# A change to a kernel

A Trainium2 kernel in raw Bass. Each change is traced through the code before it is run; then its result is given, and at the end why.

## The inputs

From the reference program:

~~~python
kernel_name = 'mk_gnn_preln_d1_gnn_r8_a7d820'
~~~

The reference program's inputs, by name, type and shape:

~~~text
x: float32 [18750, 64]
src: int32 [318750]
dst: int32 [318750]
edge_weight1: float32 [318750, 1]
L0_gnn_nbW0: float32 [64, 64]
L0_gnn_nbb0: float32 [64]
L0_gnn_selfW0: float32 [64, 64]
L0_gnn_selfb0: float32 [64]
L0_gnn_attW0: float32 [128, 1]
L0_gnn_attb0: float32 [1]
L0_gnn_nbW1: float32 [64, 64]
L0_gnn_nbb1: float32 [64]
L0_gnn_selfW1: float32 [64, 64]
L0_gnn_selfb1: float32 [64]
L0_gnn_attW1: float32 [128, 1]
L0_gnn_attb1: float32 [1]
~~~

## The kernel

This version passes the check below. Parts that the changes do not touch are left out, as marked.

~~~python
import concourse.bass as bass
from concourse import mybir
from contextlib import ExitStack
N, D, E = 18750, 64, 318750
P = 128
HI = -(-N // P)
NP = P * HI
CH = 8
SE = CH * P
RJ = 3
RP = -(-E // (SE * RJ))
NS = RP * RJ
# ... lines 13 to 16 left out
NC = NS * CH
# ... lines 18 to 24 left out
PIECES = 7
# ... lines 26 to 33 left out
CT = 2 * CH
T = NS // 2
ST = CT * P
HB = HI + 1
HS = HI + 2
RECS = 7
# ... lines 40 to 44 left out
TR = ST + GAP
# ... lines 46 to 52 left out
def build(nc, x, src, dst, noise, params, out):
# ... lines 54 to 66 left out
    start_d = nc.dram_tensor("start_d", (T, HB), f32).ap()
# ... lines 68 to 70 left out
    with ctx:
        def sb(name, shape, dt):
            return ctx.enter_context(nc.sbuf_tensor(name, shape, dt))
        def sem(name):
            return ctx.enter_context(nc.semaphore(name))
        cur = sb("cur", [P, HI * D], f32)
        work = sb("work", [P, HI * D], f32)
# ... lines 78 to 84 left out
        iota_all = sb("iota", [P, HS], f32)
# ... lines 86 to 90 left out
        bias = [sb(f"bias{L}", [P, 1], f32) for L in range(2)]
# ... lines 92 to 108 left out
        psG = ctx.enter_context(nc.psum_tensor("psG", [P, 6, 512], f32))
# ... lines 110 to 118 left out
        widx = sb("widx", [P, WG, HB], i32)
        window_row = sb("window_row", [P, 2, WG], f32)
        ids = sb("ids", [P, 2, WG * WIN], i16)
        summed = sb("summed", [P, 2, D], f32)
        iota = iota_all[:, 0:HI]
        lo_bc, row_bc = bcast[:, 0:2, :], bcast[:, 2:4, :]
        def edges_f32(slot):
            return edge[:, slot * NC:(slot + 2) * NC].bitcast(f32)
        hif, rowf, ga, logit, gb, chif, coli = (edges_f32(s) for s in (0, 2, 4, 6, 9, 11, 13))
        coli = coli.bitcast(i32)
        lof = edge[:, 8 * NC:9 * NC]
        rec_unsorted = edge[:, 0:7 * NC].rearrange("p (m c) -> p m c", m=RECS)
        key = edge[:, 7 * NC:8 * NC]
        rec = edge[:, 8 * NC:15 * NC].rearrange("p (m c) -> p m c", m=RECS)
        row_unsorted, col_unsorted, noise_unsorted = (edges_f32(s) for s in (8, 10, 12))
        def words(first, count):
            return work[:, first:first + count]
        flat_merge = merge[:, :, :, :].rearrange("p a k n -> p (a k n)")
        merge_bf = flat_merge.bitcast(bf16)
        iota_key = merge_bf[:, 0:HS * CT].rearrange("p (n k) -> p n k", k=CT)
# ... lines 139 to 145 stand in the diff
        alike_before = words(4944, 256).bitcast(bf16).rearrange("p (u k m) -> p u k m", u=2, k=CT)
        lane_slot = words(5200, 32).bitcast(bf16).rearrange("p (s n) -> p s n", s=2)
        picked, dup = words(5232, 32), words(5264, 32)
        position = words(5296, 32).bitcast(i32)
        lane_slot_int = words(5328, 64).bitcast(i32).rearrange("p (s n) -> p s n", s=2)
        start_row = work[0:1, 5392:5392 + 2 * HB].rearrange("p (h n) -> p h n", h=2)
        keyf = words(HI * D - NC, NC)
        temps = [words(i * NC, NC) for i in range(3)]
        spread_rec = bcast[:, :, :].rearrange("p a e -> p (a e)")[:, 0:2 * RECS * CT * CT].bitcast(bf16).rearrange("p (h m j k) -> p h m j k", h=2, m=RECS, j=CT)
        picks = [t.bitcast(bf16).rearrange("p (k n) -> p k n", k=CT) for t in (scratch[:, 0:CT * HB // 2], words(5700, CT * HB // 2))]
        ends = scratch[0:1, 1200:1200 + 2 * NS].rearrange("p (m t u) -> p m t u", m=2, u=2)
        base_row = scratch[0:1, 1200 + 2 * NS:1200 + 2 * NS + T]
        base_wide = scratch[0:1, 0:2 * T].rearrange("p (m t) -> p m t", m=2)
        starts = scratch[:, 1300:1300 + WG * HB].rearrange("p (g b) -> p g b", g=WG)
        runs = scratch[:, 1300 + WG * HB:1300 + 2 * WG * HB].rearrange("p (g b) -> p g b", g=WG)
        TB = (TBLOCKS + 1) * P
        turned = [flat_merge.bitcast(u16)[:, 0:TB], scratch[:, 0:TB // 2].bitcast(u16), bcast[:, :, :].rearrange("p a e -> p (a e)")[:, 0:TB],
                  words(3 * NC, TB // 2).bitcast(u16)]
        window_one_hot = scratch[:, 0:SE].bitcast(bf16).rearrange("p (h n) -> p h n", h=2)
        dist = scratch[:, SE:SE + SE // 2].bitcast(bf16)
        junk = [t.rearrange("p (k n) -> p k n", k=CH) for t in (flat_merge[:, 0:CH * HI], scratch[:, 0:CH * HI])]
# ... lines 167 to 181 left out
        col_one_hots = scratch[:, 0:2 * ST // 2].bitcast(bf16).rearrange("p (h e) -> p h e", h=2)
        scaled = flat_merge[:, 0:2 * CT * D].rearrange("p (h j d) -> p h j d", h=2, j=CT)
# ... lines 184 to 199 left out
        dve_step, dve_to_act, act_to_dve = sem("dve_step"), sem("dve_to_act"), sem("act_to_dve")
# ... lines 201 to 208 left out
        hi_one_hot_ready = sem("hi_one_hot_ready")
        lo_one_hot_ready, sums_added, row_sums_ready = sem("lo_one_hot_ready"), sem("sums_added"), sem("row_sums_ready")
        y_ready, y_stored = sem("y_ready"), sem("y_stored")
        weighted_by_act, weighted_by_dve = sem("weighted_by_act"), sem("weighted_by_dve")
        dist_ready, logits_ready, sigmoid_ready, gather_index_ready, fetched_kept = (sem(n) for n in ("dist_ready", "logits_ready", "sigmoid_ready", "gather_index_ready", "fetched_kept"))
        a_fetched = [sem("a_fetched0"), sem("a_fetched1")]
        a_ready, a_stored = sem("a_ready"), sem("a_stored")
        span_ready, widest_ready, local_ready, b_ready, b_stored = (sem(n) for n in ("span_ready", "widest_ready", "local_ready", "b_ready", "b_stored"))
        near_rows_loaded, near_cols_loaded, near_b_loaded, msg_cols_loaded, y_window_loaded = ([sem(f"{n}{h}") for h in range(2)] for n in ("near_rows_loaded", "near_cols_loaded", "near_b_loaded", "msg_cols_loaded", "y_window_loaded"))
        far_cols_loaded = [sem(f"far_cols_loaded{v}") for v in range(FAR // 2)]
        far_b_loaded = [sem(f"far_b_loaded{u}") for u in range(FAR)]
        window_one_hot_ready, y_spread, y_kept = sem("window_one_hot_ready"), sem("y_spread"), sem("y_kept")
        tables_cleared = [sem("tables_cleared0"), sem("tables_cleared1")]
        msg_rows_loaded = [sem("msg_rows_loaded0"), sem("msg_rows_loaded1")]
        count_step, scatter_index_ready, merge_ready, merged, message_ready = (sem(n) for n in ("count_step", "scatter_index_ready", "merge_ready", "merged", "message_ready"))
        y_fetched = [sem("y_fetched0"), sem("y_fetched1")]
        table_added = [sem(f"table_added{k}") for k in range(CH)]
        table_loaded = [sem(f"table_loaded{k}") for k in range(4)]
# ... lines 227 to 233 stand in the diff
        gaps_cleared, x_normed = sem("gaps_cleared"), sem("x_normed")
        y_step, y3_ready = sem("y_step"), sem("y3_ready")
        residual_piece_loaded = [sem("residual_piece_loaded0"), sem("residual_piece_loaded1")]
        col_hots_ready, y_taken, scaled_ready, first_part, rest_ready, second_part, third_part = (sem(n) for n in ("col_hots_ready", "y_taken", "scaled_ready", "first_part", "rest_ready", "second_part", "third_part"))
        ids_ready, q_hots_ready, bucket_summed, bucket_reduced = (sem(n) for n in ("ids_ready", "q_hots_ready", "bucket_summed", "bucket_reduced"))
        bucket_scaled = sem("bucket_scaled")
        windows_loaded = [sem("windows_loaded0"), sem("windows_loaded1")]
        def slot(u):
            return u % GP % 2
        def lag(u):
            return 1 if u % GP == 0 else 2
        def wait(eng, semaphore, value):
            if not isinstance(value, int) or value > 0:
                eng.wait_ge(semaphore, value)
        def steps(eng, first, end, body):
            body(first)
            with eng.Fori(first + 1, end - 1) as i:
                body(i)
# ... lines 252 to 264 left out
        def _(sp):
# ... lines 266 to 272 left out
            for L, (nbW, nbb, selfW, selfb, attW, attbias) in enumerate(params):
                sp.dma_start(W[L][:, 0:D], nbW).then_inc(weights_loaded, 16)
                sp.dma_start(W[L][:, D:2 * D], selfW).then_inc(weights_loaded, 16)
                sp.dma_start(bias[L][0:D, :], nbb.rearrange("(d o) -> d o", o=1)).then_inc(weights_loaded, 16)
                sp.dma_start(bias[L][D:P, :], selfb.rearrange("(d o) -> d o", o=1)).then_inc(weights_loaded, 16)
# ... lines 278 to 280 left out
                sp.dma_start(attb[L][:, :], attbias.rearrange("(a o) -> a o", o=1).to_broadcast([P, 1])).then_inc(weights_loaded, 16)
# ... lines 282 to 291 left out
            sp.dma_start(base_all[:, :], base_d.rearrange("(o n) -> o n", o=1).to_broadcast([P, T])).then_inc(base_loaded, 16)
            sp.wait_ge(constants_ready, 9)
            gaps = msg_d.rearrange("(t r) w -> t (r w)", t=T)[:, ST * MR:TR * MR]
# ... lines 295 to 324 left out
            def spread(d, t):
                return d[bass.ds(t * SE, SE)].rearrange("(o f) -> o f", o=1).to_broadcast([P, SE])
            for L in range(2):
# ... lines 328 to 334 left out
                def load_lo(i):
                    for t, d in enumerate((rlo_d, clo_d)):
                        wait(sp, one_hot_ready[t], base + i)
                        sp.dma_start(lo_bc[:, t, :], d[bass.ds(i * SE, SE)].rearrange("(o f) -> o f", o=1).to_broadcast([P, SE])).then_inc(lo_loaded[t], 16)
                def load_cols_local(i):
                    later = not isinstance(i, int) or i > NA // FAR
                    for v, pair in enumerate(far_bc):
# ... lines 342 to 344 left out
                        sp.dma_start(pair.rearrange("p h e -> p (h e)"),
                                     crel_d[bass.ds(t * SE, 2 * SE)].rearrange("(o f) -> o f", o=1).to_broadcast([P, 2 * SE])).then_inc(far_cols_loaded[v], 16)
# ... lines 347 to 373 left out
                def load_row(i):
                    for h in range(2):
                        wait(sp, merge_ready, base + i * 2 + h - 1)
                        sp.dma_start(row_bc[:, h, :], row_d[bass.ds((i * 2 + h) * SE, SE)].rearrange("(o f) -> o f", o=1).to_broadcast([P, SE])).then_inc(msg_rows_loaded[h], 16)
# ... lines 378 to 385 left out
                def load_superstep(i):
                    for h in range(2):
                        t = i * 2 + h
                        wait(sp, col_hots_ready, L * T + t - 1)
                        sp.dma_start(bcast[:, 2 * h:2 * h + 2, :].rearrange("p a e -> p (a e)"),
                                     crel_d[bass.ds(t * ST, ST)].rearrange("(o f) -> o f", o=1).to_broadcast([P, ST])).then_inc(msg_cols_loaded[h], 16)
# ... lines 392 to 424 left out
        def _(pool):
            pool.iota(iota_all[:, :], [[1, HS]], base=0, channel_multiplier=0, allow_small_or_imprecise_dtypes=True).then_inc(constants_ready, 1)
# ... lines 427 to 437 left out
            pool.affine_select(out=earlier[:, :], in_=earlier[:, :], compare_op=ALU.is_gt, fill=0.0, base=0,
                               pattern=[[-1, P]], channel_multiplier=1).then_inc(constants_ready, 1)
            pool.iota(iota_key, [[1, HS], [0, CT]], base=0, channel_multiplier=0, allow_small_or_imprecise_dtypes=True).then_inc(constants_ready, 1)
# ... lines 441 to 448 left out
            for L in range(2):
# ... lines 450 to 457 left out
                def fetch(i, last=False):
                    for h in range(2):
# ... lines 460 to 466 left out
                        if h == 1 or not isinstance(i, int) or i > 0:
                            keep(i - 1 + h, 1 - h)
                        if not (last and h == 1):
# ... lines 470 to 488 left out
                def add_messages(t, u):
                    pool.wait_ge(message_ready, base + t + 1)
                    for k in range(CH):
                        wait(pool, table_added[k], (base + t) * 16)
                        pool.nop(nofuse=True)
                        pool.indirect_dma_start(
                            out=tab_d[L][k], out_offset=bass.IndirectOffsetOnAxis(ap=ridx[:, u, k:k + 1], axis=0),
                            in_=msg[:, u, k, :], in_offset=None, compute_op=ALU.add).then_inc(table_added[k], 16)
# ... lines 497 to 500 left out
                        pool.wait_ge(scatter_index_ready, base + t + 1)
                        wait(pool, merged, base + t - 1)
                        pool.nop(nofuse=True)
                        for k in range(CH):
                            pool.indirect_dma_start(
                                out=y_edge[:, h, k, :], out_offset=None, in_=y_d[L],
                                in_offset=bass.IndirectOffsetOnAxis(ap=cidx[:, h, k:k + 1], axis=0)).then_inc(y_fetched[h], 16)
                        add_messages(t, u)
                with pool.If(is_local):
                    for h in range(2):
                        pool.wait_ge(messages_stored[h], 8 * T * (L + 1))
                    for b in range(HI):
                        load_windows(b)
                with pool.Else():
                    pool.wait_ge(y_stored, 16 * YP * (L + 1))
                    pool.wait_ge(tables_cleared[L], 16 * CH * 8)
                    steps(pool, 0, NS // 4, body)
                    for k in range(CH):
                        pool.wait_ge(table_added[k], 16 * NS * (L + 1))
# ... lines 520 to 540 stand in the diff
                    act.wait_ge(column_turned, n + 1)
                    if g < TURNS - 1:
                        act.activation(turned[c][:, g * 4 * P:(g + 1) * 4 * P], psG[:, n % 6, 0:4 * P], ACT.Copy).then_inc(column_kept, 1)
                    else:
                        act.activation(turned[c][:, g * 4 * P:TBLOCKS * P], psG[:, n % 6, 0:(TBLOCKS % 4) * P], ACT.Copy)
                        act.activation(turned[c][0:TREST, TBLOCKS * P:TB], psG[0:TREST, n % 6, (TBLOCKS % 4) * P:(TBLOCKS % 4 + 1) * P], ACT.Copy).then_inc(column_kept, 1)
                    n += 1
            act.wait_ge(dve_to_act, 1)
            act.activation(logit[:, :], ga[:, :], ACT.Ln).then_inc(act_to_dve, 1)
            act.activation(gb[:, :], ga[:, :], ACT.Ln, bias=1.0, scale=-1.0).then_inc(act_to_dve, 1)
            def deviations(p_):
                act.wait_ge(dve_to_act, 2 + p_)
                act.activation(st[:, 1, :], st[:, 0, :], ACT.Sqrt, bias=eps[:, 0:1], scale=1.0 / D).then_inc(act_to_dve, 1)
            deviations(0)
            act.wait_ge(weights_loaded, 16 * 14)
            act.wait_ge(constants_ready, 11)
            act.wait_ge(local_ready, 1)
            is_local = act.value_load(local[0:1, 0:1], min_val=0, max_val=1)
            for L in range(2):
                base = L * NS
                def stage(p_, u):
                    n = L * NG + p_ * GP + u
                    wait(act, group_transposed, n + 1 - lag(u))
                    act.activation(x_staged[:, slot(u), :], X[L][:, bass.ds((p_ * GP + u) * (GH * D), GH * D)], ACT.Copy).then_inc(group_staged, 1)
                def transposed(p_, u):
# ... lines 566 to 568 left out
                    act.activation(hT[slot(u)], psG[0:D, slot(u), 0:GH * P], ACT.Copy).then_inc(hT_ready, 1)
                def hidden(p_, u):
# ... lines 571 to 573 left out
                    act.activation(rT[slot(u)], psG[:, 2 + slot(u), 0:GH * P], ACT.Relu, bias=bias[L][:, 0:1]).then_inc(rT_ready, 1)
                def keep_ab(p_, u):
                    g = p_ * GP + u
                    act.wait_ge(scores_ready, L * NG + g + 1)
                    act.activation(ab[:, bass.ds(g * GH, GH), :].rearrange("p h t -> p (h t)"),
                                   psG[:, 4 + slot(u), 0:2 * GH], ACT.Copy).then_inc(scores_kept, 1)
                def node_piece(p_):
                    last = isinstance(p_, int) and p_ == PIECES - 1
                    for u in range(GP):
                        if not last and u == GP - 2:
# ... lines 584 to 586 left out
                        if not (last and u >= GP - 2):
                            stage(p_, u + 2)
                        if not (last and u == GP - 1):
                            transposed(p_, u + 1)
                        hidden(p_, u)
                        if not isinstance(p_, int) or p_ * GP + u > 0:
# ... lines 593 to 599 left out
                def col_one_hot(i):
                    for h in range(2):
# ... lines 602 to 604 left out
                        act.activation(dist, row_bc[:, h, :], ACT.Abs, bias=npid[:, 0:1]).then_inc(dist_ready, 1)
                        act.wait_ge(dist_ready, L * NA + t + 1)
                        wait(act, gathered[1], base + t - 1)
                        act.activation(window_one_hot[:, h, :], dist, ACT.Relu, bias=1.0, scale=-1.0).then_inc(one_hot_ready[1], 1)
# ... lines 609 to 612 left out
                def weigh(i):
                    for h in range(2):
# ... lines 615 to 617 left out
                        for k in range(CH - 1):
                            act.activation(lo_weighted[L][:, h, k, :], lo_one_hot[L][:, h, :, k], ACT.Copy,
                                           scale=ga[:, bass.ds(t * CH + k, 1)]).then_inc(weighted_by_act, 1)
                def load_windows(i):
                    for u in range(1, FAR, 2):
                        t = i * FAR + u
                        if not isinstance(i, int) or i > NA // FAR:
# ... lines 625 to 640 left out
                def messages(t, u):
# ... lines 642 to 644 left out
                    act.activation(msg[:, u, :, :].rearrange("p k d -> p (k d)"), psG[:, u % 2, :], ACT.Copy).then_inc(message_ready, 1)
# ... lines 646 to 648 left out
                def first_bf16(i, h):
# ... lines 650 to 652 left out
                    act.activation(staged[:, h, :, 0:D], scaled[:, h, :, :], ACT.Copy).then_inc(first_part, 1)
                    act.activation(staged[:, h, :, MW:MW + 1].bitcast(u16), rowf[:, bass.ds(t * CT, CT)].unsqueeze(2), ACT.Copy)
                def second_bf16(t, h):
                    act.wait_ge(rest_ready, L * T + t + 1)
                    act.activation(staged[:, h, :, D:2 * D], scaled[:, h, :, :], ACT.Copy).then_inc(second_part, 1)
                def store_messages(t, h):
                    act.wait_ge(third_part, L * T + t + 1)
                    act.dma_start(msg_d[bass.ds(t * TR, ST), :].rearrange("(l j) w -> l (j w)", j=CT),
                                  staged[:, h, :, :].rearrange("p j w -> p (j w)")).then_inc(messages_stored[h], 16)
                def body_local(i):
                    for h in range(2):
                        t = i * 2 + h
                        first_bf16(i, h)
                        if h == 1 or not isinstance(i, int) or i > 0:
# ... lines 667 to 686 left out
        def _(dve):
            chained = [0]
            def link(ins):
                chained[0] += 1
                ins.then_inc(dve_step, 1)
                dve.wait_ge(dve_step, chained[0])
# ... lines 693 to 698 left out
            def split(a, q, r):
                link(dve.tensor_scalar(q.bitcast(i32), a, 1.0 / HI, None, ALU.mult))
                link(dve.tensor_copy(q, q.bitcast(i32)))
                link(dve.scalar_tensor_tensor(r, q, -float(HI), a, ALU.mult, ALU.add))
                link(dve.scalar_tensor_tensor(q, r, 0.0, q, ALU.is_lt, ALU.subtract))
                link(dve.scalar_tensor_tensor(q, r, float(HI), q, ALU.is_ge, ALU.subtract))
                link(dve.scalar_tensor_tensor(a, q, -float(HI), a, ALU.mult, ALU.add))
# ... lines 706 to 715 left out
            for a, d in enumerate((row_unsorted, col_unsorted, noise_unsorted)):
                dv = d.rearrange("q (p j k) -> q j k p", j=RJ, k=CH)
                for j in range(RJ):
                    for kk in range(2):
                        dve.wait_ge(chunks_transposed, n + 1)
                        dve.tensor_copy(dv[:, j, 4 * kk:4 * kk + 4, :],
                                        psG[:, n % 6, 0:4 * RP].rearrange("q (k p) -> q k p", k=4)).then_inc(transposes_kept, 1)
                        n += 1
            dve.wait_ge(transposes_kept, n)
            dve.wait_ge(ends_loaded, 16)
            link(dve.tensor_reduce(base_wide[:, 0, :], ends[:, 0, :, :], AX.X, ALU.min))
            link(dve.tensor_reduce(base_wide[:, 1, :], ends[:, 1, :, :], AX.X, ALU.max))
            link(dve.tensor_scalar(base_row, base_wide[:, 0, :], float(NP - P), None, ALU.min))
            dve.sem_inc(base_ready, 1)
            link(dve.tensor_copy(bases[:, :].rearrange("p (t u) -> p t u", u=2), base_row.unsqueeze(2).to_broadcast([1, T, 2])))
            link(dve.tensor_tensor(base_wide[:, 1, :], base_wide[:, 1, :], base_row, ALU.subtract))
            link(dve.tensor_reduce(wide[0:1, 0:1], base_wide[:, 1, :], AX.X, ALU.max))
            t0, t1 = temps[0], temps[1]
            split(row_unsorted, t0, t1)
            link(dve.tensor_copy(rec_unsorted[:, 0, :], t0))
            link(dve.tensor_copy(rec_unsorted[:, 1, :], row_unsorted))
            link(dve.tensor_scalar(t1, t0, float(P), float(HI), ALU.is_ge, ALU.mult))
            link(dve.tensor_tensor(key, row_unsorted, t1, ALU.add))
# ... lines 739 to 745 stand in the diff
            link(dve.tensor_tensor(t1, t0, rec_unsorted[:, 5, :], ALU.subtract))
            link(dve.tensor_copy(rec_unsorted[:, 6, :], t1))
# ... lines 748 to 763 stand in the diff
                keys = key[:, bass.ds(i * 2 * CT, 2 * CT)].rearrange("p (u k) -> p u k", u=2)
                step(1, dve.tensor_tensor(alike, keys.unsqueeze(3).to_broadcast([P, 2, CT, CT]), keys.unsqueeze(2).to_broadcast([P, 2, CT, CT]), ALU.is_equal))
                step(2, dve.tensor_tensor(alike_before, alike, lower.unsqueeze(1).to_broadcast([P, 2, CT, CT]), ALU.mult))
                step(3, dve.tensor_reduce(dup.rearrange("p (u k) -> p u k", u=2), alike_before, AX.X, ALU.add))
                for h in range(2):
# ... lines 769 to 782 stand in the diff
                step(8, dve.tensor_tensor(slot_of, iota_j.unsqueeze(1).to_broadcast([P, 2, CT, CT]),
                                          lane_slot[:, 1, :].rearrange("p (u k) -> p u k", u=2).unsqueeze(2).to_broadcast([P, 2, CT, CT]), ALU.is_equal))
                for h in range(2):
                    t = i * 2 + h
                    wait(dve, records_moved, t - 1)
                    dve.tensor_tensor(place[:, h, :, :], iota_key[:, 0:P, :], lane_slot[:, 0, h * CT:(h + 1) * CT].unsqueeze(1).to_broadcast([P, P, CT]), ALU.is_equal)
# ... lines 789 to 796 stand in the diff
                dve.wait_ge(start_row_stored[h], 8 * T)
            dve.wait_ge(base_loaded, 16)
            t0, t1, t2 = temps
            dve.tensor_copy(t0, lof).then_inc(column_ready, 1)
            link(dve.tensor_copy(hif, rec[:, 1, :]))
            dve.scalar_tensor_tensor(rowf, lof, float(HI), hif, ALU.mult, ALU.add).then_inc(column_ready, 1)
            link(dve.tensor_copy(t1, rec[:, 2, :]))
            link(dve.scalar_tensor_tensor(t2, t1, float(HI), rec[:, 3, :], ALU.mult, ALU.add))
            link(dve.tensor_tensor(ga, rec[:, 4, :], rec[:, 5, :], ALU.add))
            link(dve.tensor_tensor(ga, ga, rec[:, 6, :], ALU.add))
            link(dve.tensor_copy(coli, t2))
            t2v = t2.rearrange("p (t k) -> p t k", k=CT)
            dve.tensor_tensor(t2v, t2v, base_all[:, :].unsqueeze(2).to_broadcast([P, T, CT]), ALU.subtract).then_inc(column_ready, 2)
            link(dve.tensor_copy(gb, rec[:, 3, :]))
            link(dve.tensor_copy(chif, gb))
            dve.tensor_scalar(ga, ga, EPS_NOISE, 1.0 - EPS_NOISE, ALU.max, ALU.min).then_inc(dve_to_act, 1)
            dve.wait_ge(starts_loaded, 64)
            dve.tensor_tensor(widx[0:WP, :, :], starts[0:WP, :, :], window_row[0:WP, 0, :].unsqueeze(2).to_broadcast([WP, WG, HB]), ALU.add).then_inc(span_ready, 1)
            link(dve.tensor_tensor(runs[0:WP, :, 0:HI], starts[0:WP, :, 1:HB], starts[0:WP, :, 0:HI], ALU.subtract))
            link(dve.tensor_reduce(wide[0:WP, 1:2], runs[0:WP, :, 0:HI], AX.XY, ALU.max))
            link(dve.tensor_scalar(wide[0:WP, 1:2], wide[0:WP, 1:2], float(P - 1 - RUN), None, ALU.add))
# ... lines 818 to 821 left out
            dve.tensor_scalar(local[:, :], wide[:, 1:2], float(P - 1), None, ALU.is_le).then_inc(local_ready, 1)
# ... lines 823 to 826 left out
            dve.tensor_copy(iota8[:, :, :], iota[:, 0:P].unsqueeze(2).to_broadcast([P, P, CH]))
            for p_ in range(PIECES):
# ... lines 829 to 832 left out
                link(dve.tensor_reduce(s0, piece(cur), AX.X, ALU.add))
                link(dve.tensor_scalar(s1, s0, 1.0 / D, None, ALU.mult))
                link(dve.tensor_tensor(piece(work), piece(cur), s1.unsqueeze(2).to_broadcast([P, PH, D]), ALU.subtract))
                link(dve.tensor_tensor(sq, piece(work), piece(work), ALU.mult))
                dve.tensor_reduce(s0, sq, AX.X, ALU.add).then_inc(dve_to_act, 1)
                dve.wait_ge(act_to_dve, 3 + p_)
                link(dve.reciprocal(s0, s1))
                link(dve.tensor_tensor(piece(work), piece(work), s0.unsqueeze(2).to_broadcast([P, PH, D]), ALU.mult))
                dve.tensor_scalar(piece(work), piece(work), 0.0, None, ALU.max).then_inc(x_piece_ready, 1)
                dve.wait_ge(x_piece_ready, p_ + 1)
                link(dve.tensor_tensor(piece(cur), piece(cur), piece(work), ALU.add))
            dve.sem_inc(residual_ready, 1)
            for L in range(2):
# ... lines 846 to 860 left out
                def select(t, i):
                    dve.wait_ge(gathered[t], base + i + 1)
                    wait(dve, selected[t], base + i)
                    for k in range(CH):
                        c = i * CH + k
                        ins = dve.scalar_tensor_tensor(
                            junk[t][:, k, :], iota[:, :], (hif, chif)[t][:, bass.ds(c, 1)],
                            psG[:, 3 * t + k // 3, (k % 3) * HI:(k % 3 + 1) * HI], ALU.is_equal, ALU.mult,
                            accum_out=(ga, gb)[t][:, bass.ds(c, 1)])
                    ins.then_inc(selected[t], 1)
                def gather(i, last=False):
                    one_hot(1, i)
                    select(0, i)
                    if not last:
# ... lines 875 to 880 left out
                def gather_local(i, last=False):
                    for h in range(2):
                        t = i * 2 + h
                        if not (last and h == 1):
# ... lines 885 to 887 left out
                        for k in range(CH):
                            c = t * CH + k
                            ins = dve.scalar_tensor_tensor(
                                junk[0][:, k, :], iota[:, :], hif[:, bass.ds(c, 1)],
                                psG[:, 3 * h + k // 3, (k % 3) * HI:(k % 3 + 1) * HI], ALU.is_equal, ALU.mult,
# ... lines 893 to 895 left out
                def col_values(t, parts):
                    dve.wait_ge(gathered[1], base + t + 1)
                    dve.tensor_reduce(gb[:, bass.ds(t * CH, CH)], parts.rearrange("p (k m) -> p k m", m=3), AX.X, ALU.add).then_inc(selected[1], 1)
                def gather_cols(i, last=False):
                    for u in range(FAR):
                        if not (last and u == FAR - 1):
                            far_one_hot(i + (u + 1) // FAR, (u + 1) % FAR)
                        col_values(i * FAR + u, psG[:, u % 2, 0:3 * CH])
# ... lines 904 to 922 left out
                def mask(part, a, b):
                    va, vb, vl = (t[:, a * CH:b * CH] for t in (ga, gb, logit))
                    link(dve.scalar_tensor_tensor(va, va, attb[L][:, 0:1], vb, ALU.add, ALU.add))
                    dve.tensor_tensor(va, va, vl, ALU.add).then_inc(logits_ready, 1)
                    dve.wait_ge(sigmoid_ready, len(PARTS) * L + part + 1)
                    link(dve.tensor_scalar(va, vb, ZETA - GAMMA, GAMMA, ALU.mult, ALU.add))
                    dve.tensor_scalar(va, va, 0.0, 1.0, ALU.max, ALU.min).then_inc(mask_ready, 1)
                    dve.wait_ge(mask_ready, len(PARTS) * L + part + 1)
                def scatter(i):
                    for h in range(2):
                        t = i * 2 + h
                        wait(dve, sums_added, base + t - 1)
                        dve.tensor_tensor(lo_one_hot[L][:, h, :, :], iota8[:, :, :],
                                          lof[:, bass.ds(t * CH, CH)].unsqueeze(1).to_broadcast([P, P, CH]), ALU.is_equal).then_inc(lo_one_hot_ready, 1)
                        dve.tensor_tensor(hi_one_hot[L][:, h, :, :], iota[:, :].unsqueeze(1).to_broadcast([P, CH, HI]),
                                          hif[:, bass.ds(t * CH, CH)].unsqueeze(2).to_broadcast([P, CH, HI]), ALU.is_equal).then_inc(hi_one_hot_ready, 1)
                        dve.wait_ge(lo_one_hot_ready, base + t + 1)
                        dve.tensor_scalar(lo_weighted[L][:, h, CH - 1, :], lo_one_hot[L][:, h, :, CH - 1], ga[:, bass.ds(t * CH + CH - 1, 1)],
                                          None, ALU.mult).then_inc(weighted_by_dve, 1)
# ... lines 942 to 963 left out
                dve.tensor_scalar(abr[:, 0, :], psR[:, 1, 0:HI], EPS_DEG, None, ALU.add).then_inc(dve_to_act, 1)
# ... lines 965 to 967 left out
                def local_y(p_):
# ... lines 969 to 972 left out
                    def step(n, ins):
                        ins.then_inc(y_step, 1)
                        dve.wait_ge(y_step, n0 + n)
                    wait(dve, y3_stored[h], (L * ((PIECES + 1 - h) // 2) + p_ // 2) * 16)
                    step(1, dve.tensor_tensor(rest, xp, dinv[:, p_ * PH:(p_ + 1) * PH].unsqueeze(2).to_broadcast([P, PH, D]), ALU.mult))
                    step(2, dve.tensor_copy(parts[:, :, 0:D], rest))
                    step(3, dve.tensor_tensor(rest, rest, parts[:, :, 0:D], ALU.subtract))
                    step(4, dve.tensor_copy(parts[:, :, D:2 * D], rest))
                    if L == 1:
                        dve.wait_ge(residual_piece_loaded[h], 16 * (p_ // 2 + 1))
                        dve.tensor_tensor(X[L][:, p_ * PW:(p_ + 1) * PW], X[L][:, p_ * PW:(p_ + 1) * PW], residual[:, h, :], ALU.add)
# ... lines 984 to 989 left out
                def scale(t, h):
                    dve.wait_ge(y_taken, L * T + t + 1)
                    wait(dve, third_part, L * T + t - 1)
                    dve.tensor_tensor(scaled[:, h, :, :], psG[:, 2 * h:2 * h + 2, :].rearrange("p a (j d) -> p (a j) d", d=D),
                                      ga[:, bass.ds(t * CT, CT)].unsqueeze(2).to_broadcast([P, CT, D]), ALU.mult).then_inc(scaled_ready, 1)
# ... lines 995 to 1000 left out
                def messages_local(i):
                    last = isinstance(i, int) and i == T // 2 - 1
                    for h in range(2):
                        t = i * 2 + h
                        scale(t, h)
                        if h == 1 or not isinstance(i, int) or i > 0:
                            last_part(t - 1, 1 - h)
                        if not last:
                            col_hots(i + 1, h)
                        first_rest(t, h)
                def bucket_hots(b, par, turn):
# ... lines 1012 to 1017 left out
                    for g in range(WG):
                        dve.tensor_tensor(q_one_hots[0:WP, par, g, :, :], iota_rows[0:WP, :, :],
                                          ids[0:WP, par, g * WIN:(g + 1) * WIN].unsqueeze(1).to_broadcast([WP, P, WIN]), ALU.is_equal).then_inc(q_hots_ready, 1)
                def bucket_out(b, par, piece_end=False):
                    n = L * HI + b
                    dve.wait_ge(bucket_summed, n + 1)
                    dve.tensor_reduce(summed[:, par, :], psG[:, par, 0:MW].rearrange("p (m d) -> p d m", m=3), AX.X, ALU.add).then_inc(bucket_reduced, 1)
                    dve.wait_ge(bucket_reduced, n + 1)
                    to = cur[:, bass.ds(b * D, D)]
                    if L == 0:
                        ins = dve.tensor_scalar(to, summed[:, par, :], dinv[:, bass.ds(b, 1)], None, ALU.mult)
                    else:
                        ins = dve.scalar_tensor_tensor(to, summed[:, par, :], dinv[:, bass.ds(b, 1)], to, ALU.mult, ALU.add)
# ... lines 1031 to 1056 left out
                with dve.Else():
                    for p_ in range(YP):
# ... lines 1059 to 1061 left out
                        dve.tensor_tensor(part(Y[L]), part(X[L]), dinv[:, p_ * w:(p_ + 1) * w].unsqueeze(2).to_broadcast([P, w, D]),
                                          ALU.mult).then_inc(y_ready, 1)
                    def body(i):
                        for u in range(4):
# ... lines 1066 to 1069 left out
                            for k in range(CH):
                                dve.scalar_tensor_tensor(same[:, k, :], row_bc[:, h, k * P:(k + 1) * P], rowf[:, bass.ds(c + k, 1)],
                                                         earlier[:, :], ALU.is_equal, ALU.mult, accum_out=cnt[:, k:k + 1])
# ... lines 1073 to 1076 left out
                            dve.tensor_scalar(dtmp[:, :], rowf[:, bass.ds(c, CH)], -1.0, trash[:, 0:1], ALU.mult, ALU.add).then_inc(count_step, 1)
                            dve.wait_ge(count_step, (base + t) * 2 + 1)
                            dve.scalar_tensor_tensor(dtmp[:, :], cnt[:, :], 1.0, dtmp[:, :], ALU.min, ALU.mult).then_inc(count_step, 1)
                            dve.wait_ge(count_step, (base + t) * 2 + 2)
                            dve.tensor_tensor(ridx[:, u, :], dtmp[:, :], rowf[:, bass.ds(c, CH)], ALU.add).then_inc(scatter_index_ready, 1)
                            wait(dve, merged, base + t - 1)
                            for k in range(CH):
                                ins = dve.tensor_scalar(merge[:, h, k, :], row_bc[:, h, k * P:(k + 1) * P], rowf[:, bass.ds(c + k, 1)],
                                                        ga[:, bass.ds(c + k, 1)], ALU.is_equal, ALU.mult)
                            ins.then_inc(merge_ready, 1)
                    steps(dve, 0, NS // 4, body)
                    def combine(i):
                        S = work[:, 4 * PW:5 * PW]
                        C = cur[:, bass.ds(i * PW, PW)]
                        dv = dinv[:, bass.ds(i * PH, PH)].unsqueeze(2).to_broadcast([P, PH, D])
                        def by_node(t):
                            return t.rearrange("p (h d) -> p h d", d=D)
                        for k in range(CH):
                            n = (L * PIECES + i) * CH + k
                            dve.wait_ge(table_loaded[k % 4], 16 * ((L * PIECES + i) * 2 + k // 4 + 1))
                            T = work[:, (k % 4) * PW:(k % 4 + 1) * PW]
# ... lines 1098 to 1101 left out
                            else:
                                dve.tensor_tensor(S, S, T, ALU.add).then_inc(table_summed, 1)
                            dve.wait_ge(table_summed, n + 1)
                        if L == 0:
                            dve.tensor_tensor(by_node(C), by_node(S), dv, ALU.mult).then_inc(x_piece_ready, 1)
                        else:
                            dve.tensor_tensor(by_node(S), by_node(S), dv, ALU.mult).then_inc(finish_step, 1)
                            dve.wait_ge(residual_loaded, 16 * (i + 1))
                            dve.wait_ge(finish_step, i * 2 + 1)
                            dve.tensor_tensor(S, S, C, ALU.add).then_inc(finish_step, 1)
                            dve.wait_ge(finish_step, i * 2 + 2)
                            dve.tensor_tensor(C, S, work[:, 5 * PW:6 * PW], ALU.add).then_inc(output_piece_ready, 1)
# ... lines 1114 to 1116 left out
        def _(pe):
            pe.wait_ge(constants_ready, 11)
            n = 0
            for a in range(3):
                if a < 2:
                    pe.wait_ge(rows_ready, a + 1)
                else:
                    pe.wait_ge(noise_loaded, 48)
                for j in range(RJ):
                    for kk in range(2):
                        if n >= 6:
                            pe.wait_ge(transposes_kept, n - 5)
                        for k in range(4):
                            f = (j * CH + kk * 4 + k) * P
                            ins = pe.transpose(psG[:, n % 6, k * RP:(k + 1) * RP], A[a][:, f:f + P], ident[0:RP, 0:RP])
                        ins.then_inc(chunks_transposed, 1)
                        n += 1
            def count_starts(t, h):
                pe.wait_ge(below_ready, t + 1)
                wait(pe, keys_picked, t - 1)
# ... lines 1137 to 1143 stand in the diff
                wait(pe, records_kept, t - 1)
                for k in range(CT):
# ... lines 1146 to 1159 stand in the diff
                pe.wait_ge(column_ready, c + 1)
                for g in range(TURNS):
                    if n >= 6:
                        pe.wait_ge(column_kept, n - 5)
                    for k in range(4):
                        f = (g * 4 + k) * P
                        w = min(P, NC - f)
                        ins = pe.transpose(psG[0:w, n % 6, k * P:(k + 1) * P], column[:, f:f + w], ident[:, :])
                    ins.then_inc(column_turned, 1)
                    n += 1
            pe.wait_ge(weights_loaded, 16 * 14)
            pe.wait_ge(local_ready, 1)
            is_local = pe.value_load(local[0:1, 0:1], min_val=0, max_val=1)
            for L in range(2):
                base = L * NS
                def transposes(p_, u):
                    n = L * NG + p_ * GP + u
                    wait(pe, hT_ready, n + 1 - lag(u))
                    pe.wait_ge(group_staged, n + 1)
                    pe.nop(nofuse=True)
                    for b in range(GH):
                        ins = pe.transpose(psG[0:D, slot(u), b * P:(b + 1) * P], x_staged[:, slot(u), b * D:(b + 1) * D], ident[:, :])
                    ins.then_inc(group_transposed, 1)
                def scores(p_, u):
# ... lines 1184 to 1186 left out
                    for b in range(GH):
                        ins = pe.matmul(psG[:, 4 + slot(u), 2 * b:2 * b + 2], rT[slot(u)][:, b * P:(b + 1) * P], att[L][:, :], start=True, stop=True)
                    ins.then_inc(scores_ready, 1)
                def node_piece(p_):
                    for u in range(GP):
                        if not (isinstance(p_, int) and p_ == PIECES - 1 and u == GP - 1):
# ... lines 1193 to 1196 left out
                        pe.matmul(psG[:, 2 + slot(u), 0:GH * P], W[L][:, :], hT[slot(u)], start=True, stop=True).then_inc(hidden_multiplied, 1)
                        if not isinstance(p_, int) or p_ * GP + u > 0:
# ... lines 1199 to 1210 left out
                def gather(i):
                    for t in range(2):
                        pe.wait_ge(one_hot_ready[t], base + i + 1)
                        wait(pe, selected[t], base + i)
                        for k in range(CH):
                            for m in range(3):
                                ins = pe.matmul(psG[:, 3 * t + k // 3, (k % 3) * HI:(k % 3 + 1) * HI],
# ... lines 1218 to 1225 left out
                def gather_local(i):
                    for h in range(2):
# ... lines 1228 to 1230 left out
                        for k in range(CH):
                            for m in range(3):
                                ins = pe.matmul(psG[:, 3 * h + k // 3, (k % 3) * HI:(k % 3 + 1) * HI],
# ... lines 1234 to 1237 left out
                def gather_cols(i):
                    for u in range(FAR):
                        pe.wait_ge(far_b_loaded[u], (i - NA // FAR + L * NB // FAR + 1) * 16)
                        col_parts(i * FAR + u, u % 2, b_window[:, u, 0:3], psG[:, u % 2, :], 2)
# ... lines 1242 to 1265 left out
                def spread_y(i):
                    for h in range(2):
# ... lines 1268 to 1271 left out
                        for k in range(CT):
                            for m in range(3):
                                ins = pe.matmul(psG[:, 2 * h + k // CH, k % CH * D:(k % CH + 1) * D], col_one_hots[:, h, k * P:(k + 1) * P],
                                                y_window[:, h, m * D:(m + 1) * D], start=m == 0, stop=m == 2)
                        ins.then_inc(y_taken, 1)
                def sum_bucket(b, par):
                    n = L * HI + b
                    wait(pe, bucket_reduced, n - 1)
                    for g in range(WG):
                        pe.wait_ge(q_hots_ready, n * WG + g + 1)
                        for s in range(WIN):
                            ins = pe.matmul(psG[:, par, 0:MW], q_one_hots[0:WP, par, g, :, s], windows[0:WP, par, g, s, 0:MW],
                                            start=g == 0 and s == 0, stop=g == WG - 1 and s == WIN - 1)
                    ins.then_inc(bucket_summed, 1)
                def body(i):
                    for h in range(2):
# ... lines 1288 to 1291 left out
                        for k in range(CH):
                            ins = pe.matmul(psG[:, h, k * D:(k + 1) * D], merge[:, h, k, :], y_edge[:, h, k, :], start=True, stop=True)
# ... lines 1294 to 1324 left out
~~~

## The check

Each version is built for the chip and then run in the instruction-level simulator with its race detector on. The run must end, and the outputs must be finite and agree with the reference within bounds. A version can fail by a data race, a semaphore race, a deadlock, NaN or inf, wrong values, a read of memory that it has not written, or a refusal by the build. The simulator fills memory that was never written with NaN and refuses most reads of bytes that still belong to an earlier tile. The race detector takes semaphore waits and drains, with what follows from them, as order. Queue order serves between TensorE's matmuls and transposes, except in the row-tile case below; on another engine it does not order a compute instruction's write after an earlier compute instruction's read, whatever the distance. It also counts as data races, when nothing orders them, two engines on one PSUM bank and 32-partition quadrant, reads included; two matmuls from different row tiles of one tiling mode into one bank and quadrant; and two Pool instructions in which different Q7 cores both read or both write the same 16 partitions, the cores being counted from each operand's start partition. A wait on an engine's compute instruction covers its earlier compute instructions. Most reads of SBUF or PSUM bytes last written under another tensor's name are refused, padding included.

## Change 1, to the kernel above

~~~diff
--- before.py
+++ after.py
@@ -139,7 +139,8 @@
         iota_j = merge_bf[:, HS * CT:HS * CT + CT * CT].rearrange("p (j k) -> p j k", k=CT)
         lower = merge_bf[:, HS * CT + CT * CT:HS * CT + 2 * CT * CT].rearrange("p (k m) -> p k m", m=CT)
         sides = merge_bf[:, HS * CT + 2 * CT * CT:HS * CT + 2 * CT * CT + 2 * P].rearrange("p (s n) -> p s n", s=2)
-        below = words(0, 2384).bitcast(bf16).rearrange("p (h n k) -> p h n k", h=2, k=CT)
+        iota_half = flat_merge[:, 1600:1600 + HB]
+        below = words(0, 2384).bitcast(bf16).rearrange("p (h k n) -> p h k n", h=2, k=CT)
         place = words(2384, 2048).bitcast(bf16).rearrange("p (h n k) -> p h n k", h=2, k=CT)
         slot_of = words(4432, 256).bitcast(bf16).rearrange("p (u j k) -> p u j k", u=2, j=CT)
         alike = words(4688, 256).bitcast(bf16).rearrange("p (u k m) -> p u k m", u=2, k=CT)
@@ -227,7 +228,7 @@
         residual_loaded, finish_step = sem("residual_loaded"), sem("finish_step")
         table_summed, output_piece_ready, output_stored = sem("table_summed"), sem("output_piece_ready"), sem("output_stored")
         ends_stored, ends_loaded, base_ready, base_stored, base_loaded = (sem(n) for n in ("ends_stored", "ends_loaded", "base_ready", "base_stored", "base_loaded"))
-        below_ready, starts_counted, keys_picked, start_row_ready = (sem(n) for n in ("below_ready", "starts_counted", "keys_picked", "start_row_ready"))
+        keys_ready, below_ready, starts_counted, keys_picked, start_row_ready = (sem(n) for n in ("keys_ready", "below_ready", "starts_counted", "keys_picked", "start_row_ready"))
         start_row_stored, messages_stored, y3_stored = ([sem(f"{n}{h}") for h in range(2)] for n in ("start_row_stored", "messages_stored", "y3_stored"))
         sort_step, placed, records_moved, records_kept = (sem(n) for n in ("sort_step", "placed", "records_moved", "records_kept"))
         starts_loaded, column_ready, column_turned, column_kept, columns_stored = (sem(n) for n in ("starts_loaded", "column_ready", "column_turned", "column_kept", "columns_stored"))
@@ -520,21 +521,31 @@
         @block.scalar
         def _(act):
             act.wait_ge(constants_ready, 16)
+            act.wait_ge(keys_ready, 1)
             def start(i, h):
                 act.wait_ge(starts_counted, i * 2 + h + 1)
                 wait(act, start_row_stored[h], i * 16)
-                act.activation(start_row[0:1, h, :], psG[0:1, h, 0:HB], ACT.Copy).then_inc(start_row_ready, 1)
+                act.activation(start_row[0:1, h, :], psG[0:1, h, 0:HB], ACT.Copy, bias=float(ST // 2)).then_inc(start_row_ready, 1)
             def keep_records(t, h):
                 act.wait_ge(records_moved, t + 1)
                 act.activation(rec[:, :, bass.ds(t * CT, CT)], psG[:, 2 + h, 0:RECS * CT].rearrange("p (m j) -> p m j", m=RECS), ACT.Copy).then_inc(records_kept, 1)
+            def mark_side(t, h):
+                wait(act, starts_counted, t - 1)
+                for k in range(CT):
+                    ins = act.activation(below[:, h, k, :], iota_all[:, :], ACT.Sign, bias=keyf[:, bass.ds(t * CT + k, 1)], scale=-1.0)
+                ins.then_inc(below_ready, 1)
             def sort_pair(i):
-                start(i, 0)
-                if not isinstance(i, int) or i > 0:
-                    keep_records(i * 2 - 1, 1)
-                start(i, 1)
-                keep_records(i * 2, 0)
+                for h in range(2):
+                    start(i, h)
+                    if not isinstance(i, int) or i > 0:
+                        keep_records(i * 2 - 2 + h, h)
+                    if not isinstance(i, int) or i < T // 2 - 1:
+                        mark_side(i * 2 + 2 + h, h)
+            for h in range(2):
+                mark_side(h, h)
             steps(act, 0, T // 2, sort_pair)
-            keep_records(T - 1, 1)
+            for h in range(2):
+                keep_records(T - 2 + h, h)
             n = 0
             for c in range(4):
                 for g in range(TURNS):
@@ -739,7 +750,7 @@
             split(col_unsorted, t0, t1)
             link(dve.tensor_copy(rec_unsorted[:, 2, :], t0))
             link(dve.tensor_copy(rec_unsorted[:, 3, :], col_unsorted))
-            link(dve.tensor_copy(keyf, key))
+            dve.tensor_scalar(keyf, key, 0.5, None, ALU.add).then_inc(keys_ready, 1)
             link(dve.tensor_copy(rec_unsorted[:, 4, :], noise_unsorted))
             link(dve.tensor_tensor(t0, noise_unsorted, rec_unsorted[:, 4, :], ALU.subtract))
             link(dve.tensor_copy(rec_unsorted[:, 5, :], t0))
@@ -748,16 +759,14 @@
             dve.wait_ge(constants_ready, 16)
             link(dve.tensor_scalar(lower, lower, 0.0, None, ALU.is_gt))
             link(dve.tensor_tensor(sides[:, 0, :], earlier[:, :], ident[:, :], ALU.add))
-            link(dve.tensor_scalar(sides[:, 1, :], sides[:, 0, :], -1.0, 1.0, ALU.mult, ALU.add))
+            link(dve.tensor_scalar(sides[:, 0, :], sides[:, 0, :], -0.5, None, ALU.mult))
+            link(dve.tensor_scalar(sides[:, 1, :], sides[:, 0, :], -1.0, -0.5, ALU.mult, ALU.add))
+            link(dve.tensor_scalar(iota_half, iota_all[:, 0:HB], 0.5, None, ALU.add))
             link(dve.tensor_scalar(window_row[:, 1, :], window_row[:, 0, :], float(T), float(WIN - T * TR), ALU.is_ge, ALU.mult))
             link(dve.scalar_tensor_tensor(window_row[:, 0, :], window_row[:, 0, :], float(TR), window_row[:, 1, :], ALU.mult, ALU.add))
             SORT = 8
-            def mark_below(t, h):
-                wait(dve, starts_counted, t - 1)
-                dve.tensor_tensor(below[:, h, :, :], iota_key, key[:, bass.ds(t * CT, CT)].unsqueeze(1).to_broadcast([P, HS, CT]), ALU.is_gt).then_inc(below_ready, 1)
             def sort_pair(i):
                 done = i * SORT
-                last = isinstance(i, int) and i == T // 2 - 1
                 def step(n, ins):
                     ins.then_inc(sort_step, 1)
                     dve.wait_ge(sort_step, done + n)
@@ -769,14 +778,11 @@
                     t = i * 2 + h
                     dve.wait_ge(start_row_ready, t + 1)
                     for k in range(CT):
-                        ins = dve.scalar_tensor_tensor(picks[h][:, k, :], iota_all[:, 0:HB], keyf[:, bass.ds(t * CT + k, 1)], psG[:, h, 0:HB],
+                        ins = dve.scalar_tensor_tensor(picks[h][:, k, :], iota_half, keyf[:, bass.ds(t * CT + k, 1)], psG[:, h, 0:HB],
                                                        ALU.is_equal, ALU.mult, accum_out=picked[:, h * CT + k:h * CT + k + 1])
                     ins.then_inc(keys_picked, 1)
                 dve.wait_ge(keys_picked, i * 2 + 2)
-                if not last:
-                    for h in range(2):
-                        mark_below(i * 2 + 2 + h, h)
-                step(4, dve.tensor_tensor(position, picked, dup, ALU.add))
+                step(4, dve.scalar_tensor_tensor(position, picked, float(ST // 2), dup, ALU.add, ALU.add))
                 step(5, dve.tensor_scalar(lane_slot_int[:, 0, :], position, 4, None, ALU.logical_shift_right))
                 step(6, dve.tensor_scalar(lane_slot_int[:, 1, :], position, CT - 1, None, ALU.bitwise_and))
                 step(7, dve.tensor_copy(lane_slot, lane_slot_int))
@@ -789,8 +795,6 @@
                     ins = dve.tensor_tensor(spread_rec[:, h, :, :, :], slot_of[:, h, :, :].unsqueeze(1).to_broadcast([P, RECS, CT, CT]),
                                             rec_unsorted[:, :, bass.ds(t * CT, CT)].unsqueeze(2).to_broadcast([P, RECS, CT, CT]), ALU.mult)
                     ins.then_inc(placed, 1)
-            for h in range(2):
-                mark_below(h, h)
             steps(dve, 0, T // 2, sort_pair)
             dve.wait_ge(records_kept, T)
             for h in range(2):
@@ -1137,7 +1141,7 @@
                 wait(pe, start_row_ready, t - 1)
                 for s in range(2):
                     for k in range(CT):
-                        ins = pe.matmul(psG[:, h, 0:HB], sides[:, s, :], below[:, h, s:s + HB, k], start=s == 0 and k == 0, stop=s == 1 and k == CT - 1)
+                        ins = pe.matmul(psG[:, h, 0:HB], sides[:, s, :], below[:, h, k, s:s + HB], start=s == 0 and k == 0, stop=s == 1 and k == CT - 1)
                 ins.then_inc(starts_counted, 1)
             def move_records(t, h):
                 pe.wait_ge(placed, t + 1)
@@ -1146,14 +1150,14 @@
                     ins = pe.matmul(psG[:, 2 + h, 0:RECS * CT], place[:, h, :, k], spread_rec[:, h, :, :, k], start=k == 0, stop=k == CT - 1)
                 ins.then_inc(records_moved, 1)
             def sort_pair(i):
-                count_starts(i * 2, 0)
-                if not isinstance(i, int) or i > 0:
-                    move_records(i * 2 - 1, 1)
-                count_starts(i * 2 + 1, 1)
-                move_records(i * 2, 0)
+                for h in range(2):
+                    if not isinstance(i, int) or i < T // 2 - 1:
+                        count_starts(i * 2 + 2 + h, h)
+                    move_records(i * 2 + h, h)
             pe.wait_ge(transposes_kept, 6 * RJ)
+            for h in range(2):
+                count_starts(h, h)
             steps(pe, 0, T // 2, sort_pair)
-            move_records(T - 1, 1)
             n = 0
             pe.wait_ge(records_kept, T)
             for c, column in enumerate((temps[0], rowf, temps[2], temps[1])):
~~~

### Trace

1. The diff, hunk by hunk.
 - Views: `below` becomes (h k n), still `words(0, 2384)`. New `iota_half` at `flat_merge[:, 1600:1600 + HB]`.
 - New semaphore `keys_ready`.
 - ACT: waits `keys_ready`, adds bias 1024 in `start`, gains `mark_side` (16 Sign ops into `below`), and reorders `keep_records`.
 - DVE: `keyf` becomes key + 0.5 and increments `keys_ready` in place of a `link`.
 - DVE: `sides` is rescaled, `iota_half` written, `mark_below` removed, picks read `iota_half`, and `position` adds 1024.
 - PE: `below` is indexed `[:, h, k, s:s + HB]`; counts run one pair ahead of moves.

2. Sizes. HI = 147, HB = 148, HS = 149. RP = ceil(318750 / 3072) = 104, NS = 312, CH = 8, so NC = 2496. T = 156, CT = 16, ST = 2048. `below` holds 2·16·149 = 4768 bf16 = 2384 words, which fits its view. The constants in `merge_bf` end at 2384 + 512 + 256 = 3152 bf16 = 1576 words, so `iota_half` at 1600 to 1748 is clear of them. `keyf` is words 6912 to 9408, and `picks[1]` ends at 5700 + 1184 = 6884, also clear.

3. Arithmetic of the count. Sign(keyf − n) is +1 when n ≤ key and −1 when n > key; the 0.5 excludes zero. `sides[:, 0]` holds −0.5·s and `sides[:, 1]` holds 0.5·s − 0.5 = −0.5·(1 − s), since the first row was already scaled. For each of the 2048 keys the term is −0.5·sign, that is the old 0/1 flag minus 0.5. The sum is the old count minus 1024. `start` adds `float(ST // 2)` = 1024 back; `position` adds the same. `iota_half` = n + 0.5 equals `keyf` exactly where n = key. The values agree, and halves and ±1 are exact in bf16.

4. PE/ACT/DVE handshake, first trips. ACT's prologue gives `below_ready` 2, and PE counts 0 and 1. In trip 0 ACT does start(0, 0), then mark_side(2, 0), which waits `starts_counted` ≥ 1, then start(1, 1) and mark_side(3, 1). PE's count_starts(2, 0) wants `below_ready` 3, `keys_picked` 1 and `start_row_ready` 1; DVE's first pick follows start(0, 0) alone. DVE then reaches `placed` 1 and 2 without needing `records_moved`. PE moves 0 and 1 between its counts.
 In trip 1 ACT keeps record 0 after start(2, 0), when PE has gone on to move_records(0, 0). PE's count 4 needs `below_ready` 5, which comes after keep_records(0, 0), satisfied by `records_moved` 1. No cycle appears.

5. Last trip, i = 77. PE skips counts and does move_records(154, 0) and (155, 1). ACT does start(154), keep_records(152), start(155), keep_records(153), then the tail keeps 154 and 155. `records_kept` reaches 156 = T, so the later waits are met. Move 154 wants `records_kept` 153, meaning records 0 to 152 kept; ACT gives that after start(154), which needs a count PE made in trip 76. The handshake closes.

6. Reuse of `below` in steady state. mark_side(t, h) waits `starts_counted` ≥ t − 1, and count t − 2 used the same half h. In-order PE completion with the increment on the last matmul covers all 32 matmuls, so this overwrite is ordered.

7. First writes of `below`: who else touches words 0 to 2384 at that time? `temps = [words(i * NC, NC) for i in range(3)]`, so t0 is words 0 to 2496 and contains the whole of `below`. In the old code the first `mark_below` came from DVE itself, after every linked use of t0. Now ACT's prologue `mark_side(0, 0)` and `mark_side(1, 1)` call `wait(act, starts_counted, -1)` and `wait(act, starts_counted, 0)`, and the helper drops both since the value is not above 0. Only `constants_ready` 16 and `keys_ready` 1 stand before them.

8. What DVE does after the increment of `keys_ready`:
 - `rec_unsorted[:, 4, :]` is copied from the noise;
 - `link(dve.tensor_tensor(t0, noise_unsorted, rec_unsorted[:, 4, :], ALU.subtract))` writes words 0 to 2496;
 - `link(dve.tensor_copy(rec_unsorted[:, 5, :], t0))` reads them;
 - `link(dve.tensor_tensor(t1, t0, rec_unsorted[:, 5, :], ALU.subtract))` reads them again.
 Each follows the point where ACT is released. `link` increments `dve_step`, on which DVE waits itself; the ACT prologue names no such wait. ACT writes columns 0 to 1192 (h = 0) and 1192 to 2384 (h = 1) of the same words.

9. Could `constants_ready` 16 hold ACT back until t0 is finished? DVE's own `dve.wait_ge(constants_ready, 16)` comes after the t0 uses, but it is a wait, not an increment. The printed increments are Pool's constant builds; part of that block is left out. None of the printed increments follows the noise split, and nothing in the diff adds such an order. The Trainium skill's architecture page says that engines run independently and are ordered only through semaphores, so DVE's t0 accesses and ACT's Sign writes have no order in either direction.

10. Other new reads. The DVE `keyf` write is no longer linked, but `keys_ready` orders it for ACT, and DVE's picks wait on `start_row_ready`, which descends from ACT after that wait. PE's read of `sides` still precedes no printed direct wait on the DVE rewrite: PE's first count now waits `below_ready` from ACT, which needs only `keys_ready`, while `sides` is written later by DVE. In the old code `below_ready` came from DVE after `sides`, so that order is lost too. PE can count with `sides` not yet scaled, or not yet written at all, since its wait `transposes_kept` 18 is earlier still.

11. Forecast. Arithmetic and handshake close, but moving the marking to ACT released it before DVE had finished with t0, whose words are `below`, and also released PE ahead of `sides`. Both pairs lack order. An unwritten `sides` read or corrupted counts may be the symptom on some schedules, but the unordered ACT write against DVE's t0 accesses comes first and stands on every schedule, so a data race is expected.

Verdict before the run: it fails with a data race (chance of passing: 4 in 100).

### Result

The version failed with a data race.

~~~text
RaceCondition: Single-core race (core 0)
WRITE(work) without proper synchronization with prior op WRITE(work) which is Activation instruction #1, but this WRITE is only synchronized with Activation instructions through #0.
Prior Instruction I-7115 : ACT Activation wait:S[keys_ready]>=1 out=[dt.bfloat16@work_set:[[18816, 128], [1, 149]]] in=[dt.float32@iota_set:[[149, 128], [1, 149]], dt.float32@work_set+6912:[[9408, 128], [1, 1]], -1, 0] func=ActivationFunctionType.Sign 
Current Instruction I-10279 : DVE TensorTensor wait:S[dve_step]>=26 out=[dt.float32@work_set:[[9408, 128], [1, 2496]]] in=[dt.float32@edge_set+14976:[[18720, 128], [1, 2496]], dt.bfloat16@edge_set+9984:[[37440, 128], [1, 2496]]] op=AluOpType.subtract  update:S[dve_step]++1
~~~

## Trying a fix

Steps 7 to 9 found this. I-7115 is the first Sign of `mark_side(0, 0)`, writing `below` behind `keys_ready` alone; I-10279 is the DVE subtract that writes 2496 words of t0. Step 10's `sides` loss has the same early release, so one later increment mends both.

~~~diff
--- before.py
+++ after.py
@@ -751,5 +751,5 @@
             link(dve.tensor_copy(rec_unsorted[:, 2, :], t0))
             link(dve.tensor_copy(rec_unsorted[:, 3, :], col_unsorted))
-            dve.tensor_scalar(keyf, key, 0.5, None, ALU.add).then_inc(keys_ready, 1)
+            link(dve.tensor_scalar(keyf, key, 0.5, None, ALU.add))
             link(dve.tensor_copy(rec_unsorted[:, 4, :], noise_unsorted))
             link(dve.tensor_tensor(t0, noise_unsorted, rec_unsorted[:, 4, :], ALU.subtract))
@@ -762,4 +762,5 @@
             link(dve.tensor_scalar(sides[:, 0, :], sides[:, 0, :], -0.5, None, ALU.mult))
             link(dve.tensor_scalar(sides[:, 1, :], sides[:, 0, :], -1.0, -0.5, ALU.mult, ALU.add))
+            dve.sem_inc(keys_ready, 1)
             link(dve.tensor_scalar(iota_half, iota_all[:, 0:HB], 0.5, None, ALU.add))
             link(dve.tensor_scalar(window_row[:, 1, :], window_row[:, 0, :], float(T), float(WIN - T * TR), ALU.is_ge, ALU.mult))
~~~

The increment now follows the linked uses of t0, `keyf` and both `sides` rows, so ACT's marks and, through `below_ready`, PE's first counts come after all of them. DVE waits for nothing from ACT between the two places, so no cycle arises, and the count stays 1. `sem_inc` after a link is already used for `base_ready`. The remaining risk is a second fault in the reordered sort loop or in left-out lines. Chance of passing: 86 in 100.

The patched version passed the check.

The pass shows that the later release satisfies the check. It proves neither half alone, the order for t0 or that for `sides`; the patched version was not run on a chip. The patch cures the fault. It gives up overlap of ACT's first marks with the `lower` and `sides` writes. Releasing ACT right after the last read of t0 would also do, if PE got its own order behind `sides`.

## Why change 1 failed

The deciding rule is from the Trainium skill's architecture page: engines run independently and only semaphores order them. Before the change, `mark_below` ran on DVE behind the linked uses of t0 and the `sides` writes, and its `below_ready` passed that order on to PE. A chip is exposed as well: overlapped writes can corrupt the noise split or the counts (not run).

The trace in hindsight. The forecast of a data race was right. Steps 7 and 8 decided it. Step 9 met left-out Pool lines; the message settles that `constants_ready` gave no order here. Step 10's `sides` hazard is not in the message; the patched version removes it by the later `keys_ready`, which reaches PE through ACT's `below_ready`. The pass also supports the count arithmetic and handshake of steps 3 to 5, in the simulator only.

To carry over. When a producer moves to another engine, check every other view of the memory it writes, and order its writes after every earlier use of those bytes; check the same for each consumer that used to inherit order from the old producer.
